# A change to a kernel

A Trainium2 kernel in raw Bass. Each change is traced through the code before it is run; then its result is given, and at the end why.

## The inputs

From the reference program:

~~~python
kernel_name = 'mk_flamingo_gated_d2_seqx_r2_d05e49'
~~~

The reference program's inputs, by name, type and shape:

~~~text
x: float32 [2, 2048, 512]
ctx_1024: float32 [2, 77, 512]
mask_BxS2_bf0: bool [2, 77]
g_xattn: float32 [2]
g_ffn: float32 [2]
L0_xattn_W: float32 [512, 512]
L0_xattn_b: float32 [512]
L0_ffn_w_up: float32 [2048, 512]
L0_ffn_w_down: float32 [512, 2048]
L1_xattn_Wq: float32 [512, 512]
L1_xattn_bq: float32 [512]
L1_xattn_Wkv: float32 [512, 1024]
L1_xattn_bkv: float32 [1024]
L1_xattn_Wout: float32 [512, 512]
L1_xattn_bout: float32 [512]
L1_ffn_gate_w: float32 [2048, 512]
L1_ffn_up_w: float32 [2048, 512]
L1_ffn_down_w: float32 [512, 2048]
L1_ffn_s_in: float32 [1]
L1_ffn_s_in_down: float32 [1]
~~~

## The kernel

This version passes the check below. Parts that the changes do not touch are left out, as marked.

~~~python
import numpy as np
import concourse.bass as bass
from concourse import mybir
from contextlib import ExitStack
F32, F16, BF16, F8 = mybir.dt.float32, mybir.dt.float16, mybir.dt.bfloat16, mybir.dt.float8e4
U8, U16, U32 = mybir.dt.uint8, mybir.dt.uint16, mybir.dt.uint32
ALU = mybir.AluOpType
ACT = mybir.ActivationFunctionType
AX = mybir.AxisListType
P = 128
B, S, D = 2, 2048, 512
M = 77
F = 2048
KD = D // P
KF = F // P
TILES = 4
T = TILES * P
GROUPS = B * S // T
HEADS, HD = 16, 32
HC = P // HD
NC = HEADS // HC
BLOCK = 16
PIECES = F * D // (P * F)
# ... lines 24 to 27 left out
FP4_PIECES = [(n, i) for n in range(3) for i in range(PIECES)]
QUANT_PARTS = 5
# ... lines 30 to 36 left out
UPS_A = 8
# ... lines 38 to 41 left out
CHUNKS = F // D
UP_SLOTS = TILES * CHUNKS
TILE_AT = (1, 6, 11, 16)
GU_AT = {TILE_AT[t] + n: 4 * t + n for t in range(TILES) for n in range(4)}
QUANT_SLOTS = [TILE_AT[t] + 4 for t in range(TILES - 1)]
UPS_AT = {0: (8,), 1: (9,), 2: (10,), 3: (11,), 5: (12, 13, 14), 7: (15,)}
# ... lines 48 to 54 left out
SLOT_MS, SLOT_RS = {5: 0, 10: 1}, {6: 0, 10: 1}
SLOT_DOWN2 = [7, 11, 15, 16]
SLOT_NORM3 = 17
T3_AT = {17: (0, 1), 18: (2, 3)}
SLOT_Q = TILE_AT[-1] + 4
SLOT_STATS1, SLOT_NORM1 = SLOT_Q, SLOT_Q + 2
# ... lines 61 to 63 left out
OUT4_AT = {TILE_AT[3] + 2: 1, SLOT_Q + NC: 2}
SLOTS = SLOT_Q + NC + 1
TAIL_PARTS = ((0, 1), (2,), (3,), (4,))
# ... lines 67 to 75 stand in the diff
          bv_r, wout, bout_r, gate_w, up_w, down_w, out):
    with ExitStack() as ctx:
        def sb(name, shape, dt):
# ... lines 79 to 86 stand in the diff
        keys0 = [sb(f"keys0{i}", [P, KD, B, M], F16) for i in range(2)]
        vals0 = [sb(f"vals0{i}", [M, B, D], F16) for i in range(2)]
        keys1 = [sb(f"keys1{i}", [P, B, NC, HC, M], F16) for i in range(2)]
        vals1 = [sb(f"vals1{i}", [M, B, D], F16) for i in range(2)]
        row_one = sb("row_one", [P, P], F16)
        crow = sb("crow", [P, B, M], F16)
        row_one_b = sb("row_one_b", [P, P], BF16)
        mrow = sb("mrow", [P, B, HC, M], BF16)
        borow = sb("borow", [P, D], F16)
        ident = sb("ident", [P, P], F32)
        ones = sb("ones", [P, 1], F32)
        powers = sb("powers", [P, 2, TILES], F32)
# ... lines 99 to 108 left out
        x_sc, x_g, h_sc, h_g, half_cg, kap, kd, cg, kap_s, hs_sc, hs_g = (each[:, i:i + 1] for i in range(11))
        xin = sb("xin", [P, TILES, D], F32)
# ... lines 111 to 117 left out
        hn = [f16_at(i * 2 * F, 2, F) for i in range(2)]
# ... lines 119 to 135 left out
        g32 = sb("g32", [P, 2, T], F32)
# ... lines 137 to 145 left out
        ms, rms, rr2 = (cols(n, TILES) for n in ("ms", "rms", "rr2"))
        ssq = sb("ssq", [P, TILES, CHUNKS], F32)
# ... lines 148 to 150 left out
        hid = sb("hid", [P, F], F32)
        pair = sb("pair", [P, 2, F], F16)
        code_all, hq = pair[:, 0, :], pair[:, 1, :].bitcast(BF16)
        spare = pair[:, :, :].rearrange("p r f -> p (r f)").bitcast(F32)
        xqt = sb("xqt", [P, TILES, KD, P], BF16)
        hqt = sb("hqt", [P, KF, P], BF16)
        th = sb("th", [P, 2, D], F32)
        NB = F // BLOCK
        amax, sc, ex, sr = (cols(n, NB) for n in ("amax", "sc", "ex", "sr"))
# ... lines 160 to 173 stand in the diff
        mask_b = xqt_rows[0:1, 2, :].bitcast(U8)[:, 0:B * M].rearrange("p (b m) -> p b m", b=B)
        w0_s = stage_w[:, 0:2048].rearrange("p (k d) -> p k d", k=KD)
        w0t_s = stage_w[:, 2048:4096].rearrange("p (k d) -> p k d", k=KD)
        wkv_s = stage_w[:, 4096:8192].rearrange("p (k d) -> p k d", k=KD)
        spare_w = spare.rearrange("p (k d) -> p k d", k=KD)
        hid_w = hid[:, :].rearrange("p (k d) -> p k d", k=KD)
# ... lines 180 to 193 stand in the diff
        sg = {n: ctx.enter_context(nc.semaphore("g_" + n)) for n in per}
        def tile_at(n, lag):
            t, c = divmod(n - lag, NC)
# ... lines 197 to 199 left out
        def state_bank(stage, t):
            return bank[t % 2 + (4 if stage == 2 and t >= 2 else 0)]
        def want_ht(eng, g, t):
# ... lines 203 to 210 stand in the diff
        @block.sync
# ... lines 212 to 219 stand in the diff
                name = f"loaded_piece{m % 2}"
                w = (gate_w, up_w, down_w)[n]
                if n < 2:
# ... lines 223 to 226 left out
            load(ct.rearrange("p k (b m) -> p k b m", b=B), ctx_t.rearrange("(k p) b m -> p k b m", p=P), "loaded_w0t")
# ... lines 228 to 230 left out
            for dst, src in ((gate_in, gates), (s_in, s_in_r), (bq, bq_c), (bk, bk_c)):
                load(dst[:, :], src, "loaded_small")
            sp.sem_inc(sg["stored"], ahead["stored"])
# ... lines 234 to 239 left out
            load(spare.rearrange("p (k d) -> p k d", k=KD), chunks(wout, KD), "loaded_o")
            for i in range(2):
                load(stage_dn[i].rearrange("p (k d) -> p k d", k=KF // 2),
# ... lines 243 to 250 stand in the diff
                    sp.wait_ge(sm["ctx_done"], 2)
                else:
                    sp.wait_ge(sm["wmax_part"], m - 1)
                load_piece(piece_in[m % 2], n, i, m)
# ... lines 255 to 267 stand in the diff
                    want(sp, made, g, CHUNKS * (t + 1))
                    if t >= 2 and i == 0:
                        want(sp, "dn", g, t - 1)
                    sp.dma_start_transpose(ht[i][:, t % 2], hn[i][:, t % 2]).then_inc(sg[done], 16)
            for m, (n, i) in enumerate(FP4_PIECES):
                if m < 2:
                    sp.wait_ge(sm["wmax_part"], len(FP4_PIECES) - 1 + m)
                else:
                    sp.wait_ge(sm["piece_read"], m - 1)
                load_piece(piece_in[m % 2], n, i, m)
                if m >= 2:
                    turn(m - 2)
                if m in HT_AFTER:
                    turn_ht(0, HT_AFTER[m])
# ... lines 282 to 289 stand in the diff
                    want(sp, "xqt", g, 16)
                sp.dma_start_transpose(xqt[:, 2 * h:2 * h + 2].rearrange("p t k c -> p (t k) c"),
                                       hq[:, 2 * h * D:2 * (h + 1) * D]).then_inc(sg["xqt"], 16)
            def turn_h(g, t):
                want(sp, "hq", g, t + 1)
                if t:
                    want(sp, "dn4", g, t)
                sp.dma_start_transpose(hqt[:, :, :], hq[:, :]).then_inc(sg["hqt"], 16)
            def turn_last(g, a):
                want(sp, "hq", g, TILES + a)
                want(sp, "gu", g)
                sp.dma_start_transpose(last_t[:, a * KF // 2:(a + 1) * KF // 2, :],
                                       hq[:, 2 * a * D:2 * (a + 1) * D]).then_inc(sm[f"last_turn{a}"], 16)
            def store(g, b):
                want(sp, "out4", g, 2 * b + 2)
                sp.dma_start(out_g_ap[g, b], x3[:, 2 * b:2 * b + 2, :]).then_inc(sg["stored"], 16)
            def turns(g, g1, g2):
                turn_x(g, 0)
                if g1 is not None:
                    turn_ht(g1, 0)
                    turn_ht(g1, 1)
                turn_x(g, 1)
                turn_h(g, 0)
                if g1 is not None:
# ... lines 314 to 327 stand in the diff
                    for a in range(2):
                        turn_last(g, a)
                store(g, 1)
            for g in range(GROUPS):
                turns(g, g + 1 if g + 1 < GROUPS else None, g + 2 if g + 2 < GROUPS else None)
            want(sp, "stored", GROUPS - 1)
        @block.gpsimd
        def _(pool):
            eng = nc.gpsimd
            eng.memset(ident[:, :], 0.0).then_inc(sm["pool_step"], 1)
            eng.memset(powers[:, 0, :], -0.5).then_inc(sm["pool_step"], 1)
            eng.memset(powers[:, 1, :], 0.5).then_inc(sm["pool_step"], 1)
# ... lines 340 to 343 left out
            eng.tensor_tensor(w_o[1][:, :, :], spare_w, w_o[0][:, :, :], ALU.subtract).then_inc(sm["wout_lo"], 1)
            pool.wait_ge(sm["tern_part"], 2)
            eng.tensor_tensor(wsum[:, 1:2], wsum[:, 1:2], wsum[:, 2:3], ALU.add).then_inc(sm["pool_step"], 1)
# ... lines 347 to 351 left out
            def root(stage, g):
                want(pool, f"var{stage}", g)
                eng.tensor_tensor(rstd[:, 0, :], ve[:, 0, :], powers[:, 0, :], ALU.pow).then_inc(sg[f"rstd{stage}"], 1)
            def root1(g, a):
                want(pool, "var1", g, a + 1)
                ts = slice(2 * a, 2 * a + 2)
                eng.tensor_tensor(rstd[:, 0, ts], ve[:, 0, ts], powers[:, 0, ts], ALU.pow).then_inc(sg["rstd1"], 1)
            def root4(g, a):
                want(pool, "var4", g, a + 1)
                eng.tensor_tensor(rstd[:, 1, 2 * a:2 * a + 2], ve[:, 1, 2 * a:2 * a + 2], powers[:, 0, 0:2],
                                  ALU.pow).then_inc(sg["rstd4"], 1)
            def phase_a(g3, g1):
                if g1 is not None:
                    root1(g1, 1)
                    want(pool, "var2", g1)
# ... lines 367 to 391 stand in the diff
            eng.partition_all_reduce(red[:, 2:5], wmax[:, :], P, RMAX).then_inc(sm["wsum_all"], 1)
            phase_b(0, None)
            for g in range(GROUPS - 1):
                phase_a(g, g + 1)
                phase_b(g + 1, g)
            g = GROUPS - 1
            phase_a(g, None)
            root4(g, 1)
        @block.scalar
        def _(act):
            eng = nc.scalar
            act.wait_ge(sm["loaded_small"], 4 * 16)
            eng.activation(tg[:, :], gate_in[:, :], ACT.Tanh).then_inc(sm["tanh_done"], 1)
            act.wait_ge(sm["loaded_o"], 16)
            eng.activation(w_o[0][:, :, :], spare_w, ACT.Copy).then_inc(sm["wout_hi"], 1)
# ... lines 407 to 414 left out
            def x_hi(stage, g, t):
                want(act, f"tr{stage}", g, t + 1)
                eng.activation(xt[0][:, :, t * P:(t + 1) * P],
                               state_bank(stage, t)[:, :].rearrange("p (k t) -> p k t", k=KD),
                               ACT.Copy).then_inc(sg[f"xh{stage}"], 1)
            def stage1(g, n):
# ... lines 421 to 426 left out
                if (u := tile1_at(n, 4)) is not None:
                    want(act, "p1t", g, u + 1)
                    eng.activation(pt1[0][:, u % 2, :], bank[u % 2][0:M, P:2 * P], ACT.Copy).then_inc(sg["p1h"], 1)
# ... lines 430 to 432 left out
            def up(g, s):
                t, n = divmod(s, CHUNKS)
                want(act, "up", g, s + 1)
                if s >= 2:
                    want(act, "hl", g, s - 1)
                eng.activation(g32[:, s % 2, :], bank[s % 2][:, :], ACT.Gelu).then_inc(sg["g32"], 1)
                if t >= 2 and n == 0:
                    want_ht(act, g, t - 2)
                eng.activation(hn[0][:, t % 2, n * D:(n + 1) * D], bank[s % 2][:, :], ACT.Gelu).then_inc(sg["hh"], 1)
                want(act, "g32", g, s + 1)
                eng.activation(sq[:, :], g32[:, s % 2, :], ACT.Square,
                               accum_out=ssq[:, t, n:n + 1]).then_inc(sg["sq"], 1)
            def tanh4(g, u):
# ... lines 446 to 457 stand in the diff
                    want(act, "ql", g, c - 1)
                eng.activation(q32[:, c % 2, :], bank[2 + c % 2][:, :], ACT.Identity,
# ... lines 460 to 462 left out
            def powers_of(g, n):
# ... lines 464 to 466 left out
                t, c = divmod(n, NC)
                for j in range(HC):
                    h = HC * c + j
                    last = eng.activation(p3[:, n % 2, j, :], bank[4 + n % 2][:, j * M:(j + 1) * M], ACT.Exp,
                                          bias=nm3[:, n % 2, j:j + 1], accum_out=rs3[:, t % 2, h:h + 1])
                last.then_inc(sg["p3"], 1)
            def attend(g, n):
                if 2 <= n <= TILES * NC + 1:
# ... lines 475 to 478 left out
                    eng.activation(pt3[0][0:M, m % 2], bank[6 + m % 2][0:M, :].rearrange("p (h t) -> p h t", h=HC),
                                   ACT.Copy).then_inc(sg["p3h"], 1)
# ... lines 481 to 483 left out
                if t is not None:
# ... lines 485 to 487 left out
                    eng.activation(ot[0], bank[3][:, :].rearrange("p (k t) -> p k t", k=KD),
                                   ACT.Copy).then_inc(sg["oth"], 1)
            def phase_a(g3, g1):
                for n in range(STEPS):
                    if g1 is not None:
                        stage1(g1, n)
                    if g3 is not None:
                        attend(g3, n)
                    if g1 is not None and n in UP_AT:
                        up(g1, UP_AT[n])
            def phase_b(g, s4):
# ... lines 499 to 504 stand in the diff
                        x_hi(3, g, t)
                    if s == SLOT_Q + NC - 1:
# ... lines 507 to 511 left out
            for g in range(GROUPS - 1):
                phase_a(g, g + 1)
                phase_b(g + 1, g)
            g = GROUPS - 1
# ... lines 516 to 519 left out
        def _(dve):
            eng = nc.vector
            steps = [0]
            def done(ins):
                steps[0] += 1
                ins.then_inc(sm["dve_step"], 1)
            def settle():
                dve.wait_ge(sm["dve_step"], steps[0])
            def split(hi, lo, src):
                done(eng.tensor_copy(hi, src))
                settle()
                done(eng.tensor_tensor(lo, src, hi, ALU.subtract))
# ... lines 532 to 545 left out
            eng.memset(th[0:1, 0, 0:1], 0.0).then_inc(sm["ctx_done"], 1)
            dve.wait_ge(sm["ctx_psum"], 2)
            for c in range(KD):
                src = bank[2 + c // 2][:, 256 * (c % 2):256 * (c % 2) + B * M].rearrange("p (b m) -> p b m", b=B)
# ... lines 550 to 558 left out
            eng.tensor_tensor(w_q[1][:, :, :], hid_w, w_q[0][:, :, :], ALU.subtract).then_inc(sm["split"], 1)
            dve.wait_ge(sm["loaded_kv"], 5 * 16)
            dve.wait_ge(sm["tanh_done"], 1)
# ... lines 562 to 575 left out
            for c in range(NC):
# ... lines 577 to 579 left out
                for i in range(2):
                    for j in range(HC):
                        rows = slice(HD * j, HD * (j + 1))
                        src = kt[rows].rearrange("p (b m) -> p b m", b=B)
# ... lines 584 to 593 left out
            eng.memset(th[0:1, 0, 0:1], 0.0).then_inc(sm["ctx_done"], 1)
# ... lines 595 to 611 left out
            def norm_stats(stage, g, tiles=range(TILES)):
                s = 1 if stage == 4 else 0
                ts = slice(tiles[0], tiles[-1] + 1)
# ... lines 615 to 622 left out
                eng.tensor_scalar(dst, mv[:, s, ts, 1], LN_EPS, None, ALU.add).then_inc(sg[f"var{stage}"], 1)
            def norm(stage, g, src, tiles=range(TILES)):
                want(dve, f"rstd{stage}", g, 1 + tiles[0] // 2 if stage == 1 else None)
                scale = rstd[:, 0, :]
                if stage == 2:
                    scale = sdev[:, 0, :]
                    done(eng.tensor_tensor(rn[:, :], sdev[:, 1, :], scale, ALU.mult))
                    settle()
                    done(eng.tensor_scalar(rn[:, :], rn[:, :], RMS_EPS, None, ALU.add))
# ... lines 632 to 634 left out
                    done(eng.tensor_tensor(rn[:, :], rn[:, :], scale, ALU.mult))
                    settle()
                    scale = rn[:, :]
                for t in tiles:
                    eng.tensor_scalar(xn[:, t, :], src[:, t, :], mv[:, 0, t, 0:1], scale[:, t:t + 1],
                                      ALU.subtract, ALU.mult).then_inc(sg[f"xn{stage}"], 1)
            def x_lo(stage, g, t):
                want(dve, f"xh{stage}", g, t + 1)
                sl = slice(t * P, (t + 1) * P)
# ... lines 644 to 656 stand in the diff
                        norm_stats(1, g, (2, 3))
                if n == NORM1_AT:
                    norm(1, g, xin, (2, 3))
# ... lines 660 to 665 left out
                if (u := tile1_at(n, 4)) is not None:
                    want(dve, "p1h", g, u + 1)
                    eng.tensor_tensor(pt1[1][:, u % 2, :], bank[u % 2][0:M, P:2 * P], pt1[0][:, u % 2, :],
                                      ALU.subtract).then_inc(sg["p1l"], 1)
                    done(eng.reciprocal(rr1[:, u:u + 1], rs1[:, u:u + 1]))
                if (u := tile1_at(n, 5)) is not None:
                    settle()
                    want(dve, "o1", g, u + 1)
                    eng.scalar_tensor_tensor(xin[:, u, :], bank[u % 2][:, :], rr1[:, u:u + 1],
                                             xin[:, u, :], ALU.mult, ALU.add).then_inc(sg["x1"], 1)
# ... lines 676 to 685 left out
            def mean_square(g, a):
                ts = slice(2 * a, 2 * a + 2)
# ... lines 688 to 690 left out
                eng.tensor_scalar(ms[:, ts], ms[:, ts], 1.0 / F, None, ALU.mult).then_inc(sg["ms"], 1)
            def root_scale(g, a):
                ts = slice(2 * a, 2 * a + 2)
# ... lines 694 to 700 left out
            def down2(g, t):
                want(dve, "dn", g, t + 1)
                eng.scalar_tensor_tensor(xb[:, t, :], bank[2 + t % 2][:, :], rr2[:, t:t + 1], xin[:, t, :],
                                         ALU.mult, ALU.add).then_inc(sg["x2"], 1)
# ... lines 705 to 708 left out
            def block_scales(peaks, sc, ex, sr, sc_b, scale, gain):
# ... lines 710 to 716 left out
                done(eng.scalar_tensor_tensor(sr, ex, ROUND8, sc, ALU.mult, ALU.add))
                settle()
                done(eng.scalar_tensor_tensor(sc, ex, -ROUND8, sr, ALU.mult, ALU.add))
# ... lines 720 to 722 left out
                done(eng.reciprocal(sr, sr))
                n = sc.shape[-1]
                done(eng.tensor_scalar(sc_b.rearrange("p (b two) -> p b two", two=2),
# ... lines 726 to 739 stand in the diff
                if 0 in parts:
                    done(eng.tensor_reduce(peaks, blocks, AX.X, ALU.max, apply_absolute_value=True))
                if 1 in parts:
                    block_scales(peaks, sc_, ex_, sr_, sc_b_, scale, gain)
                if 2 in parts:
                    settle()
                    done(eng.tensor_tensor(blocks, blocks, sr_.unsqueeze(2).to_broadcast([P, nb, BLOCK]), ALU.mult))
                if 3 in parts:
# ... lines 748 to 754 stand in the diff
                        done(ins)
                        settle()
                    done(eng.tensor_scalar(code.bitcast(U16), code.bitcast(U16), 0.5, 2.0 ** -9, ALU.add, ALU.mult))
                    settle()
                    done(eng.tensor_scalar(code.bitcast(U16), code.bitcast(U16), 2.0 ** 9, None, ALU.mult))
                if 4 in parts:
                    settle()
                    pairs, hq_pairs = (a.rearrange("p (b i two) -> p b i two", i=BLOCK // 2, two=2) for a in (code, hq_))
                    wide = sc_b_.rearrange("p (b two) -> p b two", two=2).unsqueeze(2).to_broadcast([P, nb, BLOCK // 2, 2])
                    eng.tensor_tensor(hq_pairs, pairs, wide, ALU.mult).then_inc(last, 1)
            def x4(g, a):
                want(dve, "rstd4", g, a + 1)
                for t in (2 * a, 2 * a + 1):
                    done(eng.tensor_scalar(xb[:, t, :], x3[:, t, :], mv[:, 1, t, 0:1], rstd[:, 1, t:t + 1],
                                           ALU.subtract, ALU.mult))
                settle()
# ... lines 771 to 797 stand in the diff
                                         ALU.add).then_inc(sg["out4"], 1)
            def prepare(m, q):
                n, i = FP4_PIECES[m]
                if q == PREPS[0][1]:
                    if i == 0:
                        block_scales(kept_w[n], th[:, 0, :], th[:, 1, :], kept_w[n], scale_w[n],
# ... lines 804 to 811 stand in the diff
                eng.tensor_reduce(nm3[:, n % 2, :], bank[4 + n % 2][:, 0:HC * M].rearrange("p (h m) -> p h m", h=HC),
                                  AX.X, ALU.max, negate=True).then_inc(sg["nm3"], 1)
            def attend(g, n):
# ... lines 815 to 825 left out
                if 3 <= n <= TILES * NC + 2:
                    m = n - 3
                    want(dve, "p3h", g, m + 1)
                    eng.tensor_tensor(pt3[1][0:M, m % 2], bank[6 + m % 2][0:M, :].rearrange("p (h t) -> p h t", h=HC),
                                      pt3[0][0:M, m % 2], ALU.subtract).then_inc(sg["p3l"], 1)
# ... lines 831 to 836 left out
                if t is not None:
                    want(dve, "oth", g, t + 1)
                    eng.tensor_tensor(ot[1], bank[3][:, :].rearrange("p (k t) -> p k t", k=KD), ot[0],
                                      ALU.subtract).then_inc(sg["otl"], 1)
                t = tile_at(n, 9)
                if t is not None:
# ... lines 843 to 845 left out
                    eng.scalar_tensor_tensor(x3[:, t, :], bank[3][:, :], tg[:, 1:2], xb[:, t, :],
                                             ALU.mult, ALU.add).then_inc(sg["x3"], 1)
# ... lines 848 to 865 left out
            def phase_b(g, s4):
                if s4 is not None:
                    norm_stats(4, s4, (2, 3))
                for s in range(SLOTS):
# ... lines 870 to 888 left out
                    if SLOT_Q < s <= SLOT_Q + NC:
                        c = s - SLOT_Q - 1
                        want(dve, "qh", g, c + 1)
                        eng.tensor_tensor(qt[1][:, c, :], q32[:, c % 2, :], qt[0][:, c, :],
                                          ALU.subtract).then_inc(sg["ql"], 1)
# ... lines 894 to 922 left out
            def block_maxima(m):
                n, i = FP4_PIECES[m]
                dve.wait_ge(sm[f"loaded_piece{m % 2}"], 16 * (m // 2 + 1))
                eng.tensor_reduce(kept[m], piece_in[m % 2].rearrange("p (b j) -> p b j", j=BLOCK),
                                  AX.X, ALU.max, apply_absolute_value=True).then_inc(sm["wmax_part"], 1)
# ... lines 928 to 933 left out
            dve.wait_ge(sm["wmax_part"], len(FP4_PIECES))
            for n in range(3):
                eng.tensor_reduce(wmax[:, n:n + 1], kept_w[n], AX.X, ALU.max).then_inc(sm["wmax_all"], 1)
# ... lines 937 to 951 left out
            scalar(half_cg[:, :], inv[:, 0:1], 0.5, ALU.mult)
            scalar(cg[:, :], inv[:, 0:1], 1.0, ALU.mult)
# ... lines 954 to 956 left out
            scalar(kap[:, :], half_cg[:, :], inv[:, 1:2], ALU.mult)
            scalar(kap[:, :], kap[:, :], s_in[:, 1:2], ALU.mult)
            scalar(h_sc[:, :], kap[:, :], 1 / FP4_MAX, ALU.mult)
            scalar(h_g[:, :], kap[:, :], SHRINK, ALU.mult)
# ... lines 961 to 968 stand in the diff
            g = GROUPS - 1
            phase_a(g, None)
            norm_stats(4, g, (2, 3))
            x4(g, 1)
            bufs = (hid, xin[:, :, :].rearrange("p t d -> p (t d)"))
            def quant_tail(t, parts):
                want(dve, "hid", g, 4 * t + 4)
                if QUANT_PARTS - 1 in parts:
                    if t:
                        want(dve, "hqt", g, 16 * t)
                    else:
                        want(dve, "xqt", g)
                quantise(bufs[t % 2], hs_sc[:, :], hs_g[:, :], parts, sg["hq"])
            def quant_last(a, parts):
# ... lines 983 to 985 left out
                quantise(bufs[1][:, 2 * a * D:2 * (a + 1) * D], hs_sc[:, :], hs_g[:, :], parts, sg["hq"],
                         tiles=(2 * a, 2 * a + 1))
# ... lines 988 to 1002 left out
        def _(pe):
            mm, tr = nc.tensor.matmul, nc.tensor.transpose
            def product(out, pairs):
                for n, (lhs, rhs) in enumerate(pairs):
                    last = mm(out, lhs, rhs, start=(n == 0), stop=(n == len(pairs) - 1))
                return last
            pe.wait_ge(sm["loaded_w0t"], 2 * 16)
            for c in range(KD):
                cs = slice(c * P, (c + 1) * P)
                last = product(bank[6 + c // 2][:, 256 * (c % 2):256 * (c % 2) + B * M],
                               [(w0t_s[:, k, cs], ct[:, k, :]) for k in range(KD)])
            last.then_inc(sm["ctx_psum"], 1)
# ... lines 1015 to 1025 left out
            for b in range(B):
                last = product(bank[4 + b][0:M, :],
                               [(ct[:, k, b * M:(b + 1) * M], wkv_s[:, k, D:2 * D]) for k in range(KD)])
            last.then_inc(sm["ctx_psum"], 1)
            pe.wait_ge(sm["tern_done"], 3)
            def x_t(stage, g, t):
# ... lines 1032 to 1041 left out
                for k in range(KD):
                    last = tr(state_bank(stage, t)[:, k * P:(k + 1) * P], xn[:, t, k * P:(k + 1) * P], ident[:, :])
                last.then_inc(sg[f"tr{stage}"], 1)
# ... lines 1045 to 1070 left out
            def up(g, s, halves=(0, 1)):
# ... lines 1072 to 1080 left out
                ts = slice(t * P, (t + 1) * P)
                for h in halves:
                    for k in range(h * KD // 2, (h + 1) * KD // 2):
                        for i in range(2):
                            last = mm(bank[s % 2][:, :], xt[i][:, k, ts], w_up[:, k, n * D:(n + 1) * D],
                                      start=(k == 0 and i == 0), stop=(k == KD - 1 and i == 1))
                if 1 in halves:
                    last.then_inc(sg["up"], 1)
            def down(g, t, q, first, halves=(0, 1)):
                if q == 0 and 0 in halves:
                    want_ht(pe, g, t)
                    if t >= 2:
                        want(pe, "x2", g, t - 1)
                    elif not first:
                        want(pe, *(("on3", g - 1) if t == 0 else ("x3", g - 1)))
                for f in [4 * q + 2 * h + j for h in halves for j in range(2)]:
                    for i in range(2):
                        last = mm(bank[2 + t % 2][:, :], ht[i][:, t % 2, f, :], w_dn[:, f, :],
                                  start=(f == 0 and i == 0), stop=(f == KF - 1 and i == 1))
                if q == 3 and 1 in halves:
# ... lines 1101 to 1121 stand in the diff
                want(pe, "hqt", g, 16 * (t + 1))
                product(bank[7][:, :], [(hqt[:, k, :], w_down[:, k, :]) for k in range(KF)]).then_inc(sg["dn4"], 1)
            def late_down(g, q):
                if q == 0:
                    want(pe, "qh", g + 1)
                    want(pe, "hqt", g)
                for k in range(4 * q, 4 * q + 4):
                    last = mm(bank[3][:, :], hqt[:, k, :], w_down[:, k, :], start=(k == 0), stop=(k == KF - 1))
                if q == 3:
                    last.then_inc(sg["dn4"], 1)
            def query(g, c):
                if c >= 2:
                    want(pe, "qh", g, c - 1)
                else:
                    want(pe, "x2", g, c + 3)
                cs = slice(c * P, (c + 1) * P)
                product(bank[2 + c % 2][:, :],
# ... lines 1139 to 1141 left out
            def scores(g, n):
                t, c = divmod(n, NC)
                b = t // 2
# ... lines 1145 to 1151 stand in the diff
                k_hi, k_lo = (a[:, b, c].rearrange("p h m -> p (h m)") for a in keys1)
                product(bank[4 + n % 2][:, 0:HC * M],
                        [(qt[0][:, c, sl], k_hi), (qt[0][:, c, sl], k_lo), (qt[1][:, c, sl], k_hi),
                         (row_one_b[:, :], mrow[:, b].rearrange("p h m -> p (h m)"))]).then_inc(sg["sc3"], 1)
            def attend(g, n):
                if 2 <= n < TILES * NC:
                    scores(g, n)
                if 4 <= n <= TILES * NC + 3:
                    m = n - 4
                    t, c = divmod(m, NC)
                    b = t // 2
                    want(pe, "p3l", g, m + 1)
                    if c == 0 and t:
                        want(pe, "on3", g, t)
                    for j in range(HC):
                        h = HC * c + j
                        es = slice(h * HD, (h + 1) * HD)
                        last = product(bank[2][:, es], [(pt3[0][0:M, m % 2, j, :], vals1[0][:, b, es]),
                                                        (pt3[0][0:M, m % 2, j, :], vals1[1][:, b, es]),
                                                        (pt3[1][0:M, m % 2, j, :], vals1[0][:, b, es])])
                    last.then_inc(sg["o3"], 1)
                if 2 <= n <= TILES * NC + 1:
# ... lines 1174 to 1179 left out
                    for j in range(HC):
                        last = tr(bank[6 + m % 2][0:M, j * P:(j + 1) * P], p3[:, m % 2, j, :], ident[:, :])
                    last.then_inc(sg["p3t"], 1)
                t = tile_at(n, 6)
                if t is not None:
# ... lines 1185 to 1189 left out
                    for k in range(KD):
                        last = tr(bank[3][:, k * P:(k + 1) * P], on3[:, k * P:(k + 1) * P], ident[:, :])
                    last.then_inc(sg["ott"], 1)
# ... lines 1193 to 1208 left out
            def phase_b(g, s4):
                for s in range(SLOTS):
# ... lines 1211 to 1214 left out
                    for kind, k, halves in FILL_AT.get(s, ()):
                        if kind == "up":
                            up(g, k, halves)
                        else:
                            down(g, *divmod(k, 4), s4 is None, halves)
                    for t in T3_AT.get(s, ()):
# ... lines 1221 to 1227 left out
                        query(g, s - SLOT_Q)
                    if s4 is not None and s in DOWN4_LAST:
                        down4(s4, DOWN4_LAST[s])
# ... lines 1231 to 1238 stand in the diff
            g = GROUPS - 1
            phase_a(g, None)
# ... lines 1241 to 1246 left out
            for k in range(KF):
                if k % (KF // 2) == 0:
                    pe.wait_ge(sm[f"last_turn{2 * k // KF}"], 16)
                last = mm(bank[7][:, :], last_t[:, k, :], w_down[:, k, :], start=(k == 0), stop=(k == KF - 1))
            last.then_inc(sg["dn4"], 1)
def kernel(x, ctx_1024, mask_BxS2_bf0, g_xattn, g_ffn, L0_xattn_W, L0_xattn_b, L0_ffn_w_up, L0_ffn_w_down,
# ... lines 1253 to 1274 left out
    ins, args = {}, {}
    for name, a in arrays.items():
        a = np.ascontiguousarray(a)
        ins[f"in_{name}"] = a
        args[name] = nc.dram_tensor(f"in_{name}", a.shape, mybir.dt.from_np(a.dtype), kind="ExternalInput").ap()
# ... lines 1280 to 1282 left out
~~~

## The check

Each version is built for the chip and then run in the instruction-level simulator with its race detector on. The run must end, and the outputs must be finite and agree with the reference within bounds. A version can fail by a data race, a semaphore race, a deadlock, NaN or inf, wrong values, a read of memory that it has not written, or a refusal by the build. The simulator fills memory that was never written with NaN and refuses most reads of bytes that still belong to an earlier tile.

## Change 1, to the kernel above

~~~diff
--- before.py
+++ after.py
@@ -67,9 +67,12 @@
 PREP_SLOTS = SLOT_STATS1
 PREPS = [(m, q) for m in range(len(FP4_PIECES)) for q in range(2, QUANT_PARTS)]
 PREP_AT = {s: PREPS[len(PREPS) * s // PREP_SLOTS:len(PREPS) * (s + 1) // PREP_SLOTS] for s in range(PREP_SLOTS)}
-POOL_MS = {UPS_A + 5: 0, UP_SLOTS: 1}
-ROOT4_AFTER = UPS_A - 4
+POOL_ROOT3 = SLOT_DOWN2[-1]
+POOL_MS0 = UPS_A + 4
+ROOT4_AFTER = UPS_A - 2
 HT_AFTER = {3: 0, 4: 1, 6: 2, 8: 3}
+WT_AT = [16 * (TILES * min(m, 2 * PIECES) + max(m - 2 * PIECES, 0)) for m in range(len(FP4_PIECES) + 1)]
+WT_DONE = WT_AT[-1]
 RADD = bass.bass_isa.ReduceOp.add
 RMAX = bass.bass_isa.ReduceOp.max
 def build(nc, x, ctx_t, ctx_n, mask, gates, s_in_r, w0, w0_t, b0_c, w_up_t, w_dn_t, wq, bq_c, wkv, bk_c,
@@ -79,8 +82,8 @@
             return ctx.enter_context(nc.sbuf_tensor(name, shape, dt))
         w_up = sb("w_up", [P, KD, F], F8)
         w_dn = sb("w_dn", [P, KF, D], F8)
-        w_gate = sb("w_gate", [P, KF, D], BF16)
-        w_gup = sb("w_gup", [P, KF, D], BF16)
+        w_gate = sb("w_gate", [P, KD, F], BF16)
+        w_gup = sb("w_gup", [P, KD, F], BF16)
         w_down = sb("w_down", [P, KF, D], BF16)
         w_q = [sb(f"w_q{i}", [P, KD, D], F16) for i in range(2)]
         w_o = [sb(f"w_o{i}", [P, KD, D], F16) for i in range(2)]
@@ -160,14 +163,12 @@
         sc_b = sb("sc_b", [P, 2 * NB], BF16)
         flat_down, flat_hqt = (a[:, :, :].rearrange("p a d -> p (a d)") for a in (w_down, hqt))
         last_t = xqt[:, :, :, :].rearrange("p t k c -> p (t k) c")
-        xqt_all = xqt[:, :, :, :].rearrange("p t k c -> p (t k c)")
         xqt_rows = xqt[:, :, :, :].rearrange("p t k c -> p t (k c)")
         NW = PIECES * NB
         kept_w = [a[:, at:at + 2 * NW].bitcast(F32) for a, at in ((flat_down, 0), (flat_down, 2 * NW), (flat_hqt, 0))]
         scale_w = [a[:, at:at + 2 * NW] for a, at in ((flat_down, 4 * NW), (flat_down, 6 * NW), (flat_hqt, 2 * NW))]
         kept = [kept_w[n][:, i * NB:(i + 1) * NB] for n, i in FP4_PIECES]
         scale_b = [scale_w[n][:, 2 * i * NB:2 * (i + 1) * NB] for n, i in FP4_PIECES]
-        piece_codes = (hq[:, :], xqt_all)
         piece_in = (hid[:, :], x3[:, :, :].rearrange("p t d -> p (t d)"))
         ct = xb[:, 0:2, :].rearrange("p a d -> p (a d)")[:, 0:KD * B * M].rearrange("p (k n) -> p k n", k=KD)
         et = g32[:, :, :].rearrange("p a d -> p (a d)")[:, 0:KD * B * M].rearrange("p (k n) -> p k n", k=KD)
@@ -180,14 +181,14 @@
         bank = [ctx.enter_context(nc.psum_tensor(f"bank{i}", [P, D], F32)) for i in range(8)]
         names = ("pool_step pool_const dve_step loaded_small loaded_w0 loaded_w0t loaded_b0 loaded_kv loaded_q "
                  "loaded_o loaded_up loaded_dn loaded_piece0 loaded_piece1 split wout_hi wout_lo ctx_psum ctx_done tern_part tern_done wsum_all "
-                 "wmax_part wmax_all piece_read piece_codes wt_even wt_odd last_turn0 last_turn1 tanh_done").split()
-        per = dict(xin0=16, xin1=16, var1=2, var2=1, var3=1, var4=2, rstd1=2, rstd2=1, rstd3=1, rstd4=2,
+                 "wmax_part wmax_all piece_read piece_codes wt_done last_turn0 last_turn1 tanh_done").split()
+        per = dict(xin=32, var1=2, var2=1, var3=1, var4=2, rstd1=2, rstd2=1, rstd3=1, rstd4=2,
                    xn1=4, xn2=4, xn3=4, tr1=4, tr2=4, tr3=4, xh1=4, xh2=4, xh3=4, xl1=4, xl2=4, xl3=4,
                    sc1=4, nm1=4, ex1=4, p1t=4, p1h=4, p1l=4, o1=4, x1=4,
                    up=16, g32=16, hh=16, hl=16, sq=16, ms=2, rms=2, ht_even=64, ht_odd=64, dn=4, x2=4,
                    qp=4, q32=4, qh=4, ql=4, sc3=16, nm3=16, p3=16, p3t=16, p3h=16,
                    p3l=16, o3=16, on3=4, ott=4, oth=4, otl=4, out3=4, x3=4,
-                   xq=2, xqt=32, gu=16, th=16, gate=16, hg=16, hid=16, hq=4, hqt=64, dn4=4,
+                   xq=2, xqt=32, gu=16, uv=16, hread=4, th=16, gate=16, hg=16, hid=16, hq=4, hqt=64, dn4=4,
                    out4=4, stored=32)
         ahead = dict(stored=per["stored"])
         sm = {n: ctx.enter_context(nc.semaphore("p_" + n)) for n in names}
@@ -203,8 +204,6 @@
             want(eng, ("ht_even", "ht_odd")[t % 2], g, 32 * (t // 2 + 1))
         def want(eng, name, g, k=None):
             eng.wait_ge(sg[name], g * per[name] + (per[name] if k is None else k) + ahead.get(name, 0))
-        def gu_bank(u, i):
-            return 4 + (2 * u + i) % 3
         x_g_ap = x.rearrange("b (g t p) d -> g b p t d", t=TILES // B, p=P)
         out_g_ap = out.rearrange("b (g t p) d -> g b p t d", t=TILES // B, p=P)
         block = ctx.enter_context(nc.Block())
@@ -212,8 +211,9 @@
         def _(sp):
             def load(dst, src, name):
                 sp.dma_start(dst, src).then_inc(sm[name], 16)
-            def load_x(g, b):
-                sp.dma_start(xin[:, 2 * b:2 * b + 2, :], x_g_ap[g, b]).then_inc(sg[f"xin{b}"], 16)
+            def load_x(g):
+                for b in range(B):
+                    sp.dma_start(xin[:, 2 * b:2 * b + 2, :], x_g_ap[g, b]).then_inc(sg["xin"], 16)
             def chunks(w, k):
                 return w.rearrange("(k p) d -> p k d", k=k)
             def load_piece(dst, n, i, m):
@@ -243,8 +243,7 @@
                      chunks(w_dn_t, KF)[:, i * KF // 2:(i + 1) * KF // 2, :], "loaded_dn")
             sp.wait_ge(sm["ctx_psum"], 3)
             load(stage_w.rearrange("p (k f) -> p k f", k=KD), chunks(w_up_t, KD), "loaded_up")
-            for b in range(B):
-                load_x(0, b)
+            load_x(0)
             sp.wait_ge(sm["split"], 1)
             for m, (n, i) in enumerate(FP4_PIECES):
                 if m < 2:
@@ -255,13 +254,13 @@
             def turn(m):
                 n, i = FP4_PIECES[m]
                 sp.wait_ge(sm["piece_codes"], m + 1)
-                done = ("wt_even", "wt_odd")[m % 2]
                 if n == 2:
-                    sp.dma_start_transpose(w_down[:, :, i * P:(i + 1) * P], piece_codes[m % 2]).then_inc(sm[done], 16)
+                    sp.dma_start_transpose(w_down[:, :, i * P:(i + 1) * P], hq[:, :]).then_inc(sm["wt_done"], 16)
                 else:
-                    sp.dma_start_transpose((w_gate, w_gup)[n][:, TILES * i:TILES * (i + 1), :]
-                                           .rearrange("p c (k j) -> p (c k) j", j=P),
-                                           piece_codes[m % 2]).then_inc(sm[done], 16)
+                    for t in range(TILES):
+                        c = TILES * i + t
+                        sp.dma_start_transpose((w_gate, w_gup)[n][:, :, c * P:(c + 1) * P],
+                                               hq[:, t * D:(t + 1) * D]).then_inc(sm["wt_done"], 16)
             def turn_ht(g, t):
                 done = ("ht_even", "ht_odd")[t % 2]
                 for i, made in enumerate(("hh", "hl")):
@@ -282,8 +281,7 @@
             for m in (-2, -1):
                 turn(len(FP4_PIECES) + m)
             want(sp, "x2", 0)
-            for b in range(B):
-                load_x(1, b)
+            load_x(1)
             def turn_x(g, h):
                 want(sp, "xq", g, h + 1)
                 if h:
@@ -314,14 +312,11 @@
                     turn_ht(g1, 2)
                     turn_ht(g1, 3)
                 turn_h(g, 1)
-                if g2 is not None:
-                    want(sp, "x2", g1, 2)
-                    load_x(g2, 0)
+                store(g, 0)
                 turn_h(g, 2)
                 if g2 is not None:
                     want(sp, "x2", g1)
-                    load_x(g2, 1)
-                store(g, 0)
+                    load_x(g2)
                 if g1 is not None:
                     turn_h(g, 3)
                 else:
@@ -367,25 +362,42 @@
                     eng.tensor_tensor(sdev[:, :, :], ve2[:, :, :], powers[:, :, :], ALU.pow).then_inc(sg["rstd2"], 1)
                 if g3 is not None:
                     root4(g3, 0)
+            def low(g, s, s4):
+                t, n = divmod(s, CHUNKS)
+                ns = slice(n * D, (n + 1) * D)
+                want(pool, "hh", g, s + 1)
+                if t >= 2 and n == 0:
+                    want_ht(pool, g, t - 2)
+                eng.tensor_tensor(hn[1][:, t % 2, ns], g32[:, s % 2, :], hn[0][:, t % 2, ns],
+                                  ALU.subtract).then_inc(sg["hl"], 1)
+                if s4 is not None and s == ROOT4_AFTER:
+                    root4(s4, 1)
+                if s == POOL_MS0:
+                    root_ms(g, 0)
+            def root_ms(g, a):
+                want(pool, "ms", g, a + 1)
+                ts = slice(2 * a, 2 * a + 2)
+                eng.tensor_tensor(rms[:, ts], ms[:, ts], powers[:, 1, ts], ALU.pow).then_inc(sg["rms"], 1)
+            def hidden(g, u):
+                n = u % 4
+                want(pool, "hg", g, u + 1)
+                want(pool, "uv", g, u + 1)
+                eng.tensor_tensor(hid[:, n * D:(n + 1) * D], hid[:, n * D:(n + 1) * D], th[:, u % 2, :],
+                                  ALU.mult).then_inc(sg["hid"], 1)
             def phase_b(g, s4):
-                for s in range(UP_SLOTS):
-                    t, n = divmod(s, CHUNKS)
-                    ns = slice(n * D, (n + 1) * D)
-                    want(pool, "hh", g, s + 1)
-                    if t >= 2 and n == 0:
-                        want_ht(pool, g, t - 2)
-                    eng.tensor_tensor(hn[1][:, t % 2, ns], g32[:, s % 2, :], hn[0][:, t % 2, ns],
-                                      ALU.subtract).then_inc(sg["hl"], 1)
-                    if s4 is not None and s == ROOT4_AFTER:
-                        root4(s4, 1)
-                    if s + 1 in POOL_MS:
-                        a = POOL_MS[s + 1]
-                        want(pool, "ms", g, a + 1)
-                        ts = slice(2 * a, 2 * a + 2)
-                        eng.tensor_tensor(rms[:, ts], ms[:, ts], powers[:, 1, ts], ALU.pow).then_inc(sg["rms"], 1)
-                root(3, g)
-                if g + 1 < GROUPS:
-                    root1(g + 1, 0)
+                for u in range(UPS_A):
+                    low(g, u, s4)
+                for s in range(SLOTS):
+                    if s4 is not None and s in GU_AT:
+                        hidden(s4, GU_AT[s])
+                    for u in UPS_AT.get(s, ()):
+                        low(g, u, s4)
+                    if SLOT_MS.get(s) == 1:
+                        root_ms(g, 1)
+                    if s == POOL_ROOT3:
+                        root(3, g)
+                    if s == SLOT_STATS1 and g + 1 < GROUPS:
+                        root1(g + 1, 0)
             root1(0, 0)
             phase_a(None, 0)
             pool.wait_ge(sm["wmax_all"], 3)
@@ -446,12 +458,20 @@
                 want(act, "gate", g, u + 1)
                 if u >= 2:
                     want(act, "hid", g, u - 1)
-                eng.activation(th[:, u % 2, :], bank[gu_bank(u, 0)][:, :], ACT.Tanh, scale=half_cg[:, :]).then_inc(sg["th"], 1)
+                eng.activation(th[:, u % 2, :], bank[4][:, :], ACT.Tanh, scale=half_cg[:, :]).then_inc(sg["th"], 1)
+            def evict_up(g, u):
+                t, n = divmod(u, 4)
+                want(act, "gu", g, u + 1)
+                if n == 0 and t:
+                    want(act, "hread", g, t)
+                elif n == 0 and g:
+                    want(act, "hread", g - 1)
+                eng.activation(hid[:, n * D:(n + 1) * D], bank[5][:, :], ACT.Copy).then_inc(sg["uv"], 1)
             def silu4(g, u):
                 want(act, "gate", g, u + 1)
                 if u >= 2:
                     want(act, "hid", g, u - 1)
-                eng.activation(th[:, u % 2, :], bank[gu_bank(u, 0)][:, :], ACT.Silu, scale=cg[:, :]).then_inc(sg["th"], 1)
+                eng.activation(th[:, u % 2, :], bank[4][:, :], ACT.Silu, scale=cg[:, :]).then_inc(sg["th"], 1)
             def query(g, c):
                 want(act, "qp", g, c + 1)
                 if c >= 2:
@@ -499,6 +519,7 @@
                 for s in range(SLOTS):
                     if s4 is not None and s in GU_AT:
                         tanh4(s4, GU_AT[s])
+                        evict_up(s4, GU_AT[s])
                     for u in UPS_AT.get(s, ()):
                         up(g, u)
                     for t in T3_AT.get(s, ()):
@@ -644,13 +665,12 @@
                 eng.tensor_tensor(xt[1][:, :, sl], state_bank(stage, t)[:, :].rearrange("p (k t) -> p k t", k=KD),
                                   xt[0][:, :, sl], ALU.subtract).then_inc(sg[f"xl{stage}"], 1)
             def stats1(g):
-                want(dve, "xin0", g)
+                want(dve, "xin", g)
                 for t in (0, 1):
                     tile_stats(1, g, xin, t)
                 norm_stats(1, g, (0, 1))
             def stage1(g, n):
                 if n in STATS1_AT:
-                    want(dve, "xin1", g)
                     for t in STATS1_AT[n]:
                         tile_stats(1, g, xin, t)
                     if STATS1_AT[n][-1] == TILES - 1:
@@ -726,14 +746,14 @@
                                        sc.unsqueeze(2).to_broadcast([P, n, 2]), 1.0 / SHRINK, None, ALU.mult))
                 settle()
                 done(eng.tensor_scalar(sr, sr, gain, None, ALU.mult))
-            def quantise(src, scale, gain, parts, last, piece=None, tiles=range(TILES)):
+            def quantise(src, scale, gain, parts, last, piece=None, tiles=range(TILES), read=None, reads=0):
                 nt = len(tiles)
                 bs, fs = (slice(tiles[0] * n, (tiles[0] + nt) * n) for n in (NB // 4, D))
                 peaks, sc_, ex_, sr_ = (a[:, bs] for a in (amax, sc, ex, sr))
                 sc_b_ = sc_b[:, 2 * bs.start:2 * bs.stop]
                 if piece is not None:
                     sr_, sc_b_ = kept[piece], scale_b[piece]
-                code, hq_ = code_all[:, fs], (hq if piece is None else piece_codes[piece % 2])[:, fs]
+                code, hq_ = code_all[:, fs], hq[:, fs]
                 tops = src.bitcast(BF16).rearrange("p (n two) -> p n two", two=2)[:, :, 1]
                 blocks = src.rearrange("p (b j) -> p b j", j=BLOCK)
                 nb = NB // 4 * nt
@@ -748,7 +768,10 @@
                     settle()
                     top = FP4_MAX * SHRINK
                     ins = eng.tensor_scalar(code, tops, top, -top, ALU.min, ALU.max)
-                    if piece is not None:
+                    if read is not None:
+                        ins.then_inc(sg[read], 1)
+                        dve.wait_ge(sg[read], reads)
+                    elif piece is not None:
                         ins.then_inc(sm["piece_read"], 1)
                         dve.wait_ge(sm["piece_read"], piece + 1)
                     else:
@@ -771,27 +794,24 @@
             def quant_x4(g, a, parts):
                 src = xb[:, 2 * a:2 * a + 2, :].rearrange("p t d -> p (t d)")
                 quantise(src, x_sc[:, :], x_g[:, :], parts, sg["xq"], tiles=(2 * a, 2 * a + 1))
-            def hidden(g, u, buf=hid):
-                n = u % 4
+            def hidden(g, u):
                 want(dve, "th", g, u + 1)
-                eng.scalar_tensor_tensor(th[:, u % 2, :], th[:, u % 2, :], 1.0, bank[gu_bank(u, 0)][:, :], ALU.add,
+                eng.scalar_tensor_tensor(th[:, u % 2, :], th[:, u % 2, :], 1.0, bank[4][:, :], ALU.add,
                                          ALU.mult).then_inc(sg["hg"], 1)
-                want(dve, "hg", g, u + 1)
-                want(dve, "gu", g, u + 1)
-                eng.tensor_tensor(buf[:, n * D:(n + 1) * D], th[:, u % 2, :], bank[gu_bank(u, 1)][:, :], ALU.mult).then_inc(sg["hid"], 1)
             def hidden_last(g, u, buf):
                 n = u % 4
                 want(dve, "th", g, u + 1)
                 want(dve, "gu", g, u + 1)
-                eng.tensor_tensor(buf[:, n * D:(n + 1) * D], th[:, u % 2, :], bank[gu_bank(u, 1)][:, :], ALU.mult).then_inc(sg["hid"], 1)
-            def quant4(g, t, parts, buf=hid):
+                eng.tensor_tensor(buf[:, n * D:(n + 1) * D], th[:, u % 2, :], bank[5][:, :], ALU.mult).then_inc(sg["hid"], 1)
+            def quant4(g, t, parts):
                 want(dve, "hid", g, 4 * t + 4)
                 if QUANT_PARTS - 1 in parts:
                     if t:
                         want(dve, "hqt", g, 16 * t)
                     else:
                         want(dve, "xqt", g)
-                quantise(buf[:, :], h_sc[:, :], h_g[:, :], parts, sg["hq"])
+                quantise(hid[:, :], h_sc[:, :], h_g[:, :], parts, sg["hq"], read="hread",
+                         reads=per["hread"] * g + t + 1)
             def out4(g, t, b=7):
                 want(dve, "dn4", g, t + 1)
                 eng.scalar_tensor_tensor(x3[:, t, :], bank[b][:, :], kd[:, :], x3[:, t, :], ALU.mult,
@@ -804,8 +824,8 @@
                                      wsc[:, n:n + 1], wg[:, n:n + 1])
                     j = len(FP4_PIECES) + m
                     dve.wait_ge(sm[f"loaded_piece{m % 2}"], 16 * (j // 2 + 1))
-                if q == QUANT_PARTS - 1 and m >= 2:
-                    dve.wait_ge(sm[("wt_even", "wt_odd")[m % 2]], 16 * (m // 2))
+                if q == QUANT_PARTS - 1 and m:
+                    dve.wait_ge(sm["wt_done"], WT_AT[m])
                 quantise(piece_in[m % 2], None, None, [q], sm["piece_codes"], m)
             def row_max(g, n):
                 want(dve, "sc3", g, n + 1)
@@ -961,8 +981,7 @@
             scalar(kd[:, :], inv[:, 2:3], tg[:, 3:4], ALU.mult)
             phase_b(0, None)
             dve.wait_ge(sm["piece_read"], len(FP4_PIECES))
-            for turned in ("wt_even", "wt_odd"):
-                dve.wait_ge(sm[turned], 16 * len(FP4_PIECES) // 2)
+            dve.wait_ge(sm["wt_done"], WT_DONE)
             for g in range(GROUPS - 1):
                 phase_a(g, g + 1)
                 phase_b(g + 1, g)
@@ -1101,21 +1120,20 @@
                     last.then_inc(sg["dn"], 1)
             def gate_up(g, u):
                 t, n = divmod(u, 4)
-                for i, w in enumerate((w_gate, w_gup)):
-                    if i == 0 and u >= 2:
-                        want(pe, "hid", g, u - 1)
-                    if i == 1 and u:
-                        want(pe, "th" if g == GROUPS - 1 else "hg", g, u)
+                ns = slice(n * D, (n + 1) * D)
+                for i, (w, read) in enumerate(((w_gate, "hg"), (w_gup, "uv"))):
+                    if u:
+                        if g < GROUPS - 1:
+                            want(pe, read, g, u)
+                        else:
+                            want(pe, "th" if read == "hg" else "hid", g, u)
                     if n == 0 and t % 2 == 0 and i == 0:
                         want(pe, "xqt", g, 16 * (t // 2 + 1))
                     if u == 0 and i == 0:
                         want(pe, "p3", g)
                         if g + 1 < GROUPS:
                             want(pe, "xl2", g + 1)
-                    if u == 1 and i == 0:
-                        want(pe, "p3l", g)
-                    last = product(bank[gu_bank(u, i)][:, :].rearrange("p (c j) -> p c j", j=P),
-                                   [(xqt[:, t, k, :], w[:, 4 * n:4 * n + 4, k * P:(k + 1) * P]) for k in range(KD)])
+                    last = product(bank[4 + i][:, :], [(xqt[:, t, k, :], w[:, k, ns]) for k in range(KD)])
                     last.then_inc(sg["gate" if i == 0 else "gu"], 1)
             def down4(g, t):
                 want(pe, *(("out4", g, t) if t else ("p3l", g)))
@@ -1145,7 +1163,8 @@
                 if t == 0:
                     want(pe, "ql", g, c + 1)
                 if n == 0 and g:
-                    want(pe, "hid", g - 1)
+                    want(pe, "uv", g - 1)
+                    want(pe, "hg", g - 1)
                 if n >= 2:
                     want(pe, "p3", g, n - 1)
                 sl = slice(t * P, (t + 1) * P)
@@ -1231,8 +1250,7 @@
             phase_a(None, 0)
             phase_b(0, None)
             pe.wait_ge(sm["piece_codes"], len(FP4_PIECES))
-            for turned in ("wt_even", "wt_odd"):
-                pe.wait_ge(sm[turned], 16 * len(FP4_PIECES) // 2)
+            pe.wait_ge(sm["wt_done"], WT_DONE)
             for g in range(GROUPS - 1):
                 phase_a(g, g + 1)
                 phase_b(g + 1, g)
~~~

### Trace

1. The hunks, in order.
- Constants: `POOL_ROOT3` = 16, `POOL_MS0` = 12, `ROOT4_AFTER` 4→6, `WT_AT` and `WT_DONE`.
- `w_gate`/`w_gup` become [P,4,2048], the same bytes as [P,16,512].
- `xqt_all` and `piece_codes` buffers go; codes go only to `hq`.
- Semaphores: `xin0/xin1`→`xin` (32), `wt_even/wt_odd`→`wt_done`, new `uv` and `hread`.
- `gu_bank` (4, 5, 6 rotating) goes; gate uses bank 4, up uses bank 5.
- SP: `load_x(g)` loads both halves; gate/up pieces turn in four transposes; `store(g,0)` moves before `turn_h(g,2)`.
- Pool: `low`, `root_ms`, `hidden`, slot-ordered `phase_b`.
- ACT: `evict_up` copies bank 5 into `hid`.
- DVE: one `xin` wait, `hread` increment in `quantise`, shorter `hidden`, new `wt_done` wait.
- PE: new waits in `gate_up` and `scores`.

2. Weight layout. Old: `w[:, c, k*P+j]` held transposed block c*4+k. New: transpose t of piece i reads `hq[:, t*D:(t+1)*D]`, four 128-wide blocks k, into `[:, :, c*P:(c+1)*P]` with c = 4i+t. So w[p,k,c*128+j] holds the same value. The product reads `w[:, k, ns]`, n=0 being columns 0..511, c=0..3; n=3 is c=12..15. The old rhs was `4*n:4*n+4`, the same columns in the same order. Both sides are 2-byte with 128 partitions. Correct values.

3. `wt_done` counts. `WT_AT[1]`=64, `WT_AT[8]`=512, `WT_AT[9]`=528, `WT_AT[12]`=576. DVE waits `WT_AT[m]` before part 4 of piece m. Could increments of turn(m) fill in for those of turn(m-1)? `turn` waits `piece_codes >= m+1`, which part 4 of piece m raises after that wait. The threshold equals everything issued so far, so no partial completion satisfies it. The Trainium skill's warning about two DMAs sharing a semaphore does not bite on a full-total wait.

4. Does that stricter wait close a cycle in group 0? turn(m-1) is issued in SP iteration m+1, after `turn_ht` of iteration m.
- m=1: turn(0) in iteration 2 needs `piece_read` 1 and codes 1. Both are earlier on DVE.
- m=6: PREPS index 20 falls in slot 11 (19..20). turn(5) follows `turn_ht(0,2)`, which needs hh/hl 12 (ups 8–11, slots 0–3) and `dn` 1, already needed by DVE at slot 7.
- m=8: index 26, slot 14. turn(7) follows `turn_ht(0,3)`: ups to 15 (slots 5, 7) and `dn` 2, already needed at slot 11.
- ACT `up(0,8)` waits for ht tile 0, issued in iteration 3 after codes 2 (index 5, slot 3). DVE slots 0–3 show no need of up 8.
No cycle.

5. Overwrites during preparation. The n=2 turns write all rows of `w_down`, where `kept_w[0..1]` and `scale_w[0..1]` live (elements 0..4095). turn(8) waits codes 9, after the last use by piece 7. Closed.

6. `xin`. `want(dve,"xin",g)` asks 32g+32, both halves; later `STATS1_AT` tiles are covered by it. `load_x(g2)` waits full `x2` of g1, so all `xin` reads by `down2` are over. Timing: `stats1(g2)` at slot 20 now needs SP past `store(g,0)` (`out4` 2, DVE slot 18 by `OUT4_AT`) and `turn_h(g,2)` (`hq` 3, `dn4` 2). Tile 2 quantises at slot 15; parts 0–3 at least had to be there, since the old `hidden` overwrote `hid` at slot 16. The lines placing part 4 are left out, but it shares `code_all` and `sc_b` with tile 3's parts. `x2` completes at slot 16. Nothing printed puts these behind slot 20.

7. `store(g,0)` before `turn_h(g,2)`: does `out4` 2 depend on hqt 48? `down4(g,1)` needs hqt 32, from `turn_h(g,1)`, already issued. `down4(g,2)` itself waits `out4` 2. DVE's `hqt` 48 wait belongs to tile 3's quantisation, which follows slot 19's `hidden`. No cycle.

8. Banks 4 and 5. `gate_up(g,0)` waits `p3` g and `xl2` g+1 before either bank is written; `nm3` precedes `p3`, and xh2 precedes xl2, so all readers are done. For u=1 gate waits `hg` 1 (DVE read bank 4 after `th`), up waits `uv` 1 (ACT read bank 5). At u=15 both ask 15. Last group: gate waits `th` (Silu is the only reader of bank 4), up waits `hid` (`hidden_last` reads bank 5). `scores(g,0)` waits full `uv` and `hg` of g-1, covering both banks. ACT and DVE never read bank 4 together: DVE waits `th` u+1, and the next tanh needs the next `gate`, which needs `hg`. The removed `p3l` wait guarded bank 6, no longer used here.

9. `hid` bytes. ACT writes piece n, `uv`; Pool waits `hg` and `uv` u+1 and multiplies in place, `hid`; DVE quantises after `hid` 4t+4. Next tile: `evict_up` u=4 waits `hread` 4g+1, raised by the part 3 instruction, the last reader of `src`. `reads` = 4g+t+1 matches. For t=0, g>0 it waits 4g. For g=0, `gu` comes after PE's wait for `piece_codes` 12, so the piece reads in `hid` are over. In the last group DVE writes `hid` itself after its own `hread` waits; Pool's increments of `hid` were all observed by `quant4(g-1,3)`. Pool touches only SBUF here, so its lack of PSUM access is respected.

10. `th` reuse. ACT tanh u≥2 waits `hid` u-1, Pool's read of u-2. For u=0 of the next group, is Pool's read of u=14 ordered? Outside the last group's `gate_up`, PE no longer waits `hid`. DVE waits full `hid` in `quant4(g-1,3)`, then raises `nm3` in phase_a; ACT exp needs it, before the next phase_b. Closed.

11. Pool order. `low` 0..7 runs, with `root4(s4,1)` after 6. ACT `up(7)` in phase_a needs hl 6, given by low(5), so the wait for `var4` 2 (DVE phase_b start) cannot hold phase_a. Slot 1: hidden 0, low 9. ACT slot 3 tanh u=2 needs `hid` 1. Slot 5: low 12, `root_ms(0)` waits `ms` 1 from DVE slot 5, whose quantisation needs `hid` 4 from Pool slot 4. Slot 6 DVE needs `rms` 1, ready. Slot 10: `root_ms(1)` needs `ms` 2; DVE needs `hid` 8 from Pool slot 9. Slot 16: hidden 12, then root 3 waits `var3`; should DVE produce it only in slot 17 after hidden 13, that needs tanh 13 with `hid` 12, done. Slot 20: `root1(g+1,0)` waits `var1` from `stats1`, before `SLOT_NORM1` 22. No cycle.

12. ACT blocked in `evict_up(4)` at slot 6 needs `hread` 1 from DVE slot 5, whose waits (`sq` 8, `hid` 4, `xqt` 32) need ACT's work only up to slot 4. Slots 11 and 16 repeat the pattern.

13. Every new access traced has an ordering wait. The riskiest is ACT writing `hid` under DVE's in-place quantisation, closed by `want(act, "hread", g, t)`. Residual risk lies in the unprinted slot order, especially the whole-`xin` wait behind `turn_h(g,2)`. The forecast is a pass.

Verdict before the run: it passes the check (chance of passing: 87 in 100).

### Result

The version passed the check.

## Why change 1 passed

A near version deadlocked:

~~~text
DeadlockException: Deadlock detected!
simulate(): machine quiescent with 54 timeline(s) still parked — deadlock:
  core 0 I-10412: parked on SemWait { wait: SyncWait { sync_type: semaphore, id: 194, ant_name: Some("g_hg"), wait_mode: sem_ge_imm, wait_value: Some(9), wait_reg: None }, receive_overhead_ns: 29 }
  core 0 I-10432: pa
~~~

From that version to this one:

~~~diff
--- before.py
+++ after.py
@@ -69,5 +69,5 @@
 PREP_AT = {s: PREPS[len(PREPS) * s // PREP_SLOTS:len(PREPS) * (s + 1) // PREP_SLOTS] for s in range(PREP_SLOTS)}
 POOL_ROOT3 = SLOT_DOWN2[-1]
-POOL_MS = {UPS_A + 5: 0, UP_SLOTS: 1}
+POOL_MS0 = UPS_A + 4
 ROOT4_AFTER = UPS_A - 2
 HT_AFTER = {3: 0, 4: 1, 6: 2, 8: 3}
@@ -373,9 +373,10 @@
                 if s4 is not None and s == ROOT4_AFTER:
                     root4(s4, 1)
-                if s + 1 in POOL_MS:
-                    a = POOL_MS[s + 1]
-                    want(pool, "ms", g, a + 1)
-                    ts = slice(2 * a, 2 * a + 2)
-                    eng.tensor_tensor(rms[:, ts], ms[:, ts], powers[:, 1, ts], ALU.pow).then_inc(sg["rms"], 1)
+                if s == POOL_MS0:
+                    root_ms(g, 0)
+            def root_ms(g, a):
+                want(pool, "ms", g, a + 1)
+                ts = slice(2 * a, 2 * a + 2)
+                eng.tensor_tensor(rms[:, ts], ms[:, ts], powers[:, 1, ts], ALU.pow).then_inc(sg["rms"], 1)
             def hidden(g, u):
                 n = u % 4
@@ -392,4 +393,6 @@
                     for u in UPS_AT.get(s, ()):
                         low(g, u, s4)
+                    if SLOT_MS.get(s) == 1:
+                        root_ms(g, 1)
                     if s == POOL_ROOT3:
                         root(3, g)
~~~

The easiest place to break is the position of `root_ms(g, 1)` in Pool's in-order stream. Pool now also makes `hid`, which DVE's `quant4` awaits. The holding line is `if SLOT_MS.get(s) == 1:`, which puts `root_ms(g, 1)` in slot 10, after hidden products 6 and 7 (slots 8 and 9) have brought `hid` to 8.

The near version's `POOL_MS` had key `UP_SLOTS` = 16, so `want(pool, "ms", g, a + 1)` with a = 1 stood right after `low` 15, in slot 7. Pool had then run `hidden` 0 to 5, so `hid` stopped at 6. DVE's slot 10 holds both the quantisation of tile 1, which waits for `hid` 8, and the mean square that raises `ms` to 2. If the quantisation comes first, Pool waits for DVE and DVE for Pool; the unprinted slot body decides that order, and the deadlock supports it.

DVE then never reaches `hidden` 8 in slot 11, so `g_hg` stays at 8. The message's wait for 9 is likely PE's before gate product 9; Pool's own wait for 9, at `hidden` 8, lies beyond slot 7. The message does not name the engine. The rule comes from the code: an engine's stream must not wait on a result whose producer needs a later instruction of that stream.

On a chip. No chip run of this version is shown, and a pass in the simulator leaves that open.

The trace in hindsight. Step 11 decided it: "Slot 10: `root_ms(1)` needs `ms` 2; DVE needs `hid` 8 from Pool slot 9". That is the ordering whose absence deadlocked the near version. Step 13 ranked `hread` as the riskiest access, while the near run failed at the Pool order. Steps 6 and 11 rested partly on unprinted slot bodies: part 4's placement in step 6, and DVE's order within slots in step 11. The pass settles, for the simulator, the doubt about the whole `xin` wait behind `turn_h(g,2)`.

To carry over. When work moves onto an in-order engine stream, check for each wait already in that stream whether its producer now needs an instruction placed later in the same stream, slot by slot.
